# A change to a kernel

A Trainium2 kernel in Tile for eight cores. Each change is traced through the code before it is run; then its result is given, and at the end why.

## The inputs

From the reference program:

~~~python
kernel_name = 'mk_xattn_ffn_d1_seqx_r8_46d296'
~~~

The reference program's inputs, by name, type and shape, before any split over the cores:

~~~text
x: bfloat16 [4, 256, 128]
ctx_1024: bfloat16 [4, 1601, 128]
L0_xattn_Wq: bfloat16 [128, 128]
L0_xattn_bq: bfloat16 [128]
L0_xattn_Wk: bfloat16 [128, 128]
L0_xattn_bk: bfloat16 [128]
L0_xattn_Wv: bfloat16 [128, 128]
L0_xattn_bv: bfloat16 [128]
L0_ffn_router_weight: bfloat16 [8, 128]
L0_ffn_router_bias: bfloat16 [8]
L0_ffn_gate_up_proj: bfloat16 [8, 128, 512]
L0_ffn_gate_up_bias: bfloat16 [8, 512]
L0_ffn_down_proj: bfloat16 [8, 256, 128]
L0_ffn_down_bias: bfloat16 [8, 128]
~~~

## The kernel

This version passes the check below.

~~~python
import math
import concourse.bass as bass
from concourse import mybir
from concourse.masks import make_identity
from concourse.replica_groups import get_cc_xor_peer_info
BF = mybir.dt.bfloat16
F32 = mybir.dt.float32
ALU = mybir.AluOpType
ACT = mybir.ActivationFunctionType
AX = mybir.AxisListType
ET = mybir.EngineType
P = 128
NK = 1601
NB = 13
TAIL = NK - 12 * P
NA = 6
WA = NA * P
WB = NK - WA
E = 8
SCALE = 1.0 / (128.0 ** 0.5)
ALPHA = 1.702
LIMIT = 7.0
CAP = LIMIT / (1.0 + math.exp(-ALPHA * LIMIT))
def input_shard_spec():
    return {
        "x": (("core_a", "core_b"), "hbm", None),
        "ctx_1024": (("core_a", "core_b"), None, None),
    }
def perm(ap):
    return ap.rearrange("p (q t) -> p t q", t=2)
def kernel(tc, ins, outs):
    nc = tc.nc
    ins = {k: v.ap() if hasattr(v, "ap") and callable(v.ap) else v[:] for k, v in ins.items()}
    out = outs[0][:]
    out_v = out.rearrange("b (q t) d -> q b (t d)", t=2)
    with (
        tc.sbuf_pool(name="sb", bufs=1) as sb,
        tc.tile_pool(name="wk", bufs=2) as wk,
        tc.psum_pool(name="pa", bufs=1) as pa,
    ):
        every = sb.tile([P, 4, 2, P], BF, name="every")
        mine = sb.tile([P, P], BF, name="mine")
        engines = {ET.PE, ET.Activation, ET.DVE, ET.Pool, ET.SP}
        with tc.manual_schedule(engines=engines):
            t = loads(tc, nc, ins, sb, every)
        with tc.collective(
            replica_groups=[list(range(8))], shared_outs=[every[:]], sems=1
        ) as cc:
            (recv,) = cc.sems
            with tc.manual_schedule(engines=engines):
                body(tc, nc, t, sb, wk, pa, mine)
            for arm in tc.SwitchCoreId([ET.Pool], n=128):
                rank = arm.logical % 8
                base = arm.logical - rank
                if rank == 0:
                    inc = 2 * sum(
                        bin(get_cc_xor_peer_info(base + r, r).peer_dma_mask).count("1")
                        for r in range(1, 8)
                    )
                    cc.wait_entry_barrier(synchronizes=[every[:]])
                    for t in range(2):
                        nc.gpsimd.tensor_copy(
                            every[0:64, 0, t, :], mine[64 * t : 64 * t + 64, :]
                        )
                    cc.wait_inc(recv, inc, acquire=[every[:]])
                else:
                    info = get_cc_xor_peer_info(arm.logical, rank)
                    b, h = rank // 2, rank % 2
                    for t in range(2):
                        cc.remote_dma(
                            every[64 * h : 64 * h + 64, b, t, :],
                            mine[64 * t : 64 * t + 64, :],
                            remote_sem=recv,
                            pid=info.peer_pid,
                            routing_id=info.peer_routing_id,
                            dma_engine_mask=info.peer_dma_mask,
                        )
            nc.sync.dma_start(out=out_v, in_=every[:].rearrange("p b t d -> p b (t d)"))
class T:
    pass
def loads(tc, nc, ins, sb, every):
    t = T()
    def mk(name, shape, dt=BF):
        x = sb.tile(list(shape), dt, name=name)
        setattr(t, name, x)
        return x
    xt = mk("xt", (P, P))
    xp = mk("xp", (P, P))
    wq = mk("wq", (P, P))
    wkk = mk("wkk", (P, P))
    wv = mk("wv", (P, P))
    cx = [mk(f"cx{i}", (P, 4, P)) for i in range(3)]
    cxt = mk("cxt", (P, P))
    bk = mk("bk", (P, 1))
    bq = mk("bq", (P, 1))
    bvb = mk("bvb", (P, P))
    rw = mk("rw", (8, P))
    rbb = mk("rbb", (P, 8))
    gu = mk("gu", (P, E, 512))
    gub = mk("gub", (P, 256))
    dn = mk("dn", (P, E, 2, P))
    dnb = mk("dnb", (E, P))
    ident = mk("ident", (P, P))
    ctx = ins["ctx_1024"][0]
    cv = ctx[0 : 12 * P, :].rearrange("(p j) d -> p j d", j=12)
    xv = ins["x"][0].rearrange("(p t) d -> t p d", t=2)
    nc.gpsimd.dma_start(out=wkk[:], in_=ins["L0_xattn_Wk"])
    nc.sync.dma_start(out=xt[:], in_=ins["x"][0])
    nc.scalar.dma_start(out=wq[:], in_=ins["L0_xattn_Wq"])
    nc.scalar.preload_act_table_set("natural_log_exp_and_others")
    for i in range(3):
        nc.sync.dma_start(out=cx[i][:], in_=cv[:, 4 * i : 4 * i + 4, :])
    nc.sync.dma_start(out=cxt[0:TAIL, :], in_=ctx[12 * P : NK, :])
    nc.sync.dma_start(out=wv[:], in_=ins["L0_xattn_Wv"])
    zero = mk("zero", (P, 512))
    nc.vector.memset(zero[:], 0.0)
    nc.vector.memset(ident[:], 0.0)
    nc.vector.memset(gub[:], 0.0)
    nc.vector.memset(gub[32:33, :], 1.0)
    epst = mk("epst", (P, 1), F32)
    nc.vector.memset(epst[:], 1e-5)
    vv = mk("vv", (P, NB, P + 1))
    nc.vector.memset(vv[:, :, P : P + 1], 1.0)
    sel8 = mk("sel8", (P, 8), F32)
    nc.vector.memset(sel8[:], 3.0e38)
    nc.gpsimd.affine_select(
        out=ident[:],
        in_=ident[:],
        compare_op=ALU.not_equal,
        fill=1.0,
        base=0,
        pattern=[[-1, P]],
        channel_multiplier=1,
    )
    with nc.allow_non_contiguous_dma(reason="bias columns"):
        nc.gpsimd.dma_start(out=bq[:], in_=ins["L0_xattn_bq"].rearrange("(p o) -> p o", o=1))
        nc.gpsimd.dma_start(out=bk[:], in_=ins["L0_xattn_bk"].rearrange("(p o) -> p o", o=1))
    nc.gpsimd.dma_start(
        out=bvb[:],
        in_=ins["L0_xattn_bv"].rearrange("(o d) -> o d", o=1).to_broadcast([P, P]),
    )
    nc.gpsimd.dma_start(
        out=rbb[:],
        in_=ins["L0_ffn_router_bias"].rearrange("(o d) -> o d", o=1).to_broadcast([P, 8]),
    )
    nc.gpsimd.memset(every[:], 0.0)
    nc.sync.dma_start(out=xp[0:64, :], in_=xv[0])
    nc.sync.dma_start(out=xp[64:128, :], in_=xv[1])
    nc.sync.dma_start(out=rw[:], in_=ins["L0_ffn_router_weight"])
    nc.sync.dma_start(
        out=gub[0:16, :], in_=ins["L0_ffn_gate_up_bias"].rearrange("e (s n) -> (e s) n", n=256)
    )
    nc.sync.dma_start(out=dnb[:], in_=ins["L0_ffn_down_bias"])
    nc.sync.dma_start(out=gu[:], in_=ins["L0_ffn_gate_up_proj"].rearrange("e h n -> h e n"))
    nc.sync.dma_start(
        out=dn[:],
        in_=ins["L0_ffn_down_proj"].rearrange("e (i c) h -> i e c h", c=2),
    )
    mk("pid", (P, P))
    mk("sel", (P, 16))
    return t
def ln_stats(nc, wk, epst, xin, between=lambda: None, after_stats=lambda: None):
    st = wk.tile([P, 6], F32, name="st")
    mv = wk.tile([P, 2], F32, name="mv")
    rs = wk.tile([P, 1], F32, name="rs")
    nc.vector.bn_stats(out=st[:], in_=xin)
    after_stats()
    nc.vector.bn_aggr(out=mv[:], in_=st[:])
    nc.scalar.activation(rs[:], mv[:, 1:2], ACT.Ln, bias=epst)
    between()
    nc.scalar.activation(rs[:], rs[:], ACT.Exp, scale=-0.5)
    return mv, rs
def body(tc, nc, t, sb, wk, pa, mine):
    z, el, rl, l_ps, rwT = attention(tc, nc, t, sb, wk, pa)
    experts(tc, nc, t, sb, wk, pa, mine, z, el, rl, l_ps, rwT)
def bank(pool, name, dt=F32, shape=(P, 512), tag="a", bufs=3):
    return pool.tile(list(shape), dt, name=name, tag=tag, bufs=bufs)
def attention(tc, nc, t, sb, wk, pa):
    ident = t.ident
    vv, cx, zero = t.vv, (t.cx0, t.cx1, t.cx2), t.zero
    def col(name):
        return sb.tile([P, 1], F32, name=name)
    def warm(dst, n, w=P):
        for _ in range(n):
            nc.tensor.matmul(dst[:, 0:w], lhsT=zero[:, 0:P], rhs=zero[:, 0:w], start=True, stop=True)
    rwT = sb.tile([P, 8], BF, name="rwT")
    with tc.psum_pool(name="pe", bufs=1) as pe:
        dmy = pe.tile([P, 512], F32, name="dmy")
        t0 = pe.tile([P, 1024], BF, name="t0")
        t1 = pe.tile([P, 1024], BF, name="t1")
        t2 = pe.tile([P, 1024], BF, name="t2")
        cxT = sb.tile([P, NK], BF, name="cxT")
        def ctx_T(i, tt):
            for j in range(4):
                nc.tensor.transpose(tt[:, j * P : (j + 1) * P], cx[i][:, j, :], ident[:])
            if i == 2:
                nc.tensor.transpose(
                    tt[:, 512 : 512 + TAIL], t.cxt[0:TAIL, :], ident[0:TAIL, 0:TAIL]
                )
        def ctx_E(eng, i, tt):
            w = 512 if i < 2 else 512 + TAIL
            eng(cxT[:, 512 * i : 512 * i + w], tt[:, 0:w])
        def v_block(i):
            v_ps = bank(pa, f"v_ps{i}", F32, (P, 4, P))
            m = 4 if i < 3 else 1
            n = P if i < 3 else TAIL
            for j in range(m):
                k = 4 * i + j
                nc.tensor.matmul(
                    v_ps[0:n, j, :],
                    lhsT=cxT[:, k * P : k * P + n],
                    rhs=t.wv[:],
                    start=True,
                    stop=True,
                )
            return lambda: nc.scalar.copy(vv[0:n, 4 * i : 4 * i + m, 0:P], v_ps[0:n, 0:m, :])
        warm(dmy, 5, 512)
        wq_ps = bank(pa, "wq_ps", BF)
        wk_ps = bank(pa, "wk_ps", BF)
        nc.tensor.transpose(wq_ps[:, 0:P], t.wq[:], ident[:])
        nc.tensor.transpose(wk_ps[:, 0:P], t.wkk[:], ident[:])
        wqT = sb.tile([P, P], BF, name="wqT")
        wkT = sb.tile([P, P], BF, name="wkT")
        mv1, rs1 = ln_stats(
            nc, wk, t.epst[:], t.xt[:], lambda: nc.scalar.copy(wqT[:], wq_ps[:, 0:P])
        )
        nc.scalar.copy(wkT[:], wk_ps[:, 0:P])
        xn = sb.tile([P, P], BF, name="xn")
        nc.vector.tensor_scalar(xn[:], t.xt[:], mv1[:, 0:1], rs1[:], ALU.subtract, ALU.mult)
        warm(dmy, 2)
        ctx_T(0, t0)
        m_ps = bank(pa, "m_ps")
        nc.tensor.matmul(m_ps[:, 0:P], lhsT=wqT[:], rhs=wkT[:], start=True, stop=True)
        mg = sb.tile([P, P], BF, name="mg")
        nc.scalar.mul(mg[:], m_ps[:, 0:P], SCALE)
        xn_ps = bank(pa, "xn_ps", BF)
        nc.tensor.transpose(xn_ps[:, 0:P], xn[:], ident[:])
        pid = t.pid
        nc.vector.tensor_copy(pid[:].rearrange("p (t q) -> p t q", t=2), perm(ident[:]))
        xnT = sb.tile([P, P], BF, name="xnT")
        nc.vector.tensor_copy(xnT[:], xn_ps[:, 0:P])
        mb_ps = bank(pa, "mb_ps")
        nc.tensor.matmul(mb_ps[:, 0:1], lhsT=wkT[:], rhs=t.bq[:], start=True, stop=True)
        b2 = col("b2")
        nc.scalar.mul(b2[:], mb_ps[:, 0:1], SCALE)
        ctx_E(nc.vector.tensor_copy, 0, t0)
        ctx_T(1, t1)
        q_ps = bank(pa, "q_ps", tag="o", bufs=1)
        nc.tensor.matmul(q_ps[:, 0:P], lhsT=mg[:], rhs=xnT[:], start=True, stop=True)
        qT = sb.tile([P, P], BF, name="qT")
        nc.vector.tensor_scalar(qT[:], q_ps[:, 0:P], b2[:], None, ALU.add)
        nc.tensor.matmul(mb_ps[:, 1:2], lhsT=wqT[:], rhs=t.bk[:], start=True, stop=True)
        g = sb.tile([P, 1], BF, name="g")
        nc.scalar.mul(g[:], mb_ps[:, 1:2], SCALE)
        bqs = sb.tile([P, 1], BF, name="bqs")
        nc.scalar.mul(bqs[:], t.bq[:], SCALE)
        ctx_E(nc.scalar.copy, 1, t1)
        ctx_T(2, t2)
        ctx_E(nc.vector.tensor_copy, 2, t2)
        v_block(0)()
        nc.tensor.matmul(q_ps[:, 256:257], lhsT=xnT[:], rhs=g[:], start=True, stop=False)
        nc.tensor.matmul(
            q_ps[:, 256:257], lhsT=bqs[:].to_broadcast([P, P]), rhs=t.bk[:], start=False, stop=True
        )
        cp, cm = col("cp"), col("cm")
        nc.vector.tensor_scalar(cp[:], q_ps[:, 256:257], 100.0, None, ALU.add)
        nc.vector.tensor_scalar(cm[:], q_ps[:, 256:257], -100.0, None, ALU.add)
    with tc.psum_pool(name="ps", bufs=1, reuse_waits="tile") as ps:
        s_a = ps.tile([P, 1024], F32, name="s_a", tag="s", bufs=2)
        s_b = ps.tile([P, 1024], F32, name="s_b", tag="s", bufs=2)
        def score(tt, o, lo, hi):
            nc.tensor.matmul(
                tt[:, o : o + hi - lo], lhsT=qT[:], rhs=cxT[:, lo:hi], start=True, stop=True
            )
        score(s_a, 0, 0, 512)
        score(s_a, 512, 512, WA)
        v_block(1)()
        score(s_b, 0, WA, WA + 512)
        score(s_b, 512, WA + 512, NK)
        nmA, negA = col("nmA"), col("negA")
        nc.vector.tensor_reduce(out=nmA[:], in_=s_a[:, 0:WA], axis=AX.X, op=ALU.max, negate=True)
        nc.vector.tensor_scalar(negA[:], nmA[:], cp[:], cm[:], ALU.min, ALU.max)
        v_block(2)()
        v_block(3)()
        nc.tensor.matmul(
            q_ps[:, 400:408], lhsT=t.rw[:], rhs=ident[0:8, 0:8], start=True, stop=True
        )
        nc.scalar.copy(rwT[:], q_ps[:, 400:408])
        xb = sb.tile([P, P], F32, name="xb")
        nc.gpsimd.tensor_tensor(out=xb[:], in0=t.xp[:], in1=t.bvb[:], op=ALU.add)
        pr = sb.tile([P, NK], BF, name="pr")
        lowA, low, fA = col("lowA"), col("low"), col("fA")
        nc.scalar.activation(pr[:, 0:512], s_a[:, 0:512], ACT.Exp, bias=negA[:])
        nc.scalar.activation(lowA[:], cp[:], ACT.Exp, bias=negA[:], scale=-1.0)
        nc.scalar.activation(pr[:, 512:WA], s_a[:, 512:WA], ACT.Exp, bias=negA[:])
        nmB, negm = col("nmB"), col("negm")
        nc.vector.tensor_reduce(out=nmB[:], in_=s_b[:, 0:WB], axis=AX.X, op=ALU.max, negate=True)
        nc.vector.tensor_scalar(negm[:], nmB[:], negA[:], cm[:], ALU.min, ALU.max)
        pT = sb.tile([P, NB, P], BF, name="pT")
        p_ps = {}
        def clampP(lo, hi, lw):
            nc.vector.tensor_scalar(pr[:, lo:hi], pr[:, lo:hi], 1.0, lw[:], ALU.min, ALU.max)
        def p_T(a, b, idt):
            tt = bank(pa, f"p_ps{a}", BF, (P, 4, P))
            p_ps[a] = tt
            for j in range(a, b):
                n = P if j < 12 else TAIL
                nc.tensor.transpose(tt[0:n, j - a, :], pr[:, j * P : j * P + n], idt[:])
        def p_E(eng, a, b):
            n = TAIL if a == 12 else P
            eng(pT[0:n, a:b, :], p_ps[a][0:n, 0 : b - a, :])
        o_ps = bank(pa, "o_ps", tag="o", bufs=1)
        def o_mm(a, b, off, start):
            for j in range(a, b):
                n = P if j < 12 else TAIL
                nc.tensor.matmul(
                    o_ps[:, off : off + P + 1],
                    lhsT=pT[0:n, j, :],
                    rhs=vv[0:n, j, :],
                    start=(start and j == a),
                    stop=(j == NA - 1 or j == NB - 1),
                )
        def fill(n, w=P):
            warm(o_ps[:, 256:384], n, w)
        clampP(0, 512, lowA)
        fill(10)
        p_T(0, 4, ident)
        clampP(512, WA, lowA)
        p_T(4, 6, ident)
        nc.scalar.activation(fA[:], negA[:], ACT.Exp, bias=negm[:], scale=-1.0)
        nc.scalar.activation(pr[:, WA : WA + 512], s_b[:, 0:512], ACT.Exp, bias=negm[:])
        nc.gpsimd.tensor_tensor(out=low[:], in0=lowA[:], in1=fA[:], op=ALU.mult)
        p_E(nc.vector.tensor_copy, 0, 4)
        nc.scalar.activation(pr[:, WA + 512 : NK], s_b[:, 512:WB], ACT.Exp, bias=negm[:])
        p_E(nc.scalar.copy, 4, 6)
        fill(3)
        o_mm(0, 4, 0, True)
        clampP(WA, WA + 512, low)
        p_T(6, 10, pid)
        clampP(WA + 512, NK, low)
        o_mm(4, 6, 0, False)
        dfA = sb.tile([P, P], BF, name="dfA")
        nc.vector.tensor_scalar(dfA[:], pid[:], fA[:], None, ALU.mult)
        p_T(10, 12, pid)
        p_T(12, 13, pid)
        oa = sb.tile([P, P + 1], BF, name="oa")
        nc.scalar.copy(oa[:], o_ps[:, 0 : P + 1])
        p_E(nc.vector.tensor_copy, 6, 10)
        p_E(nc.scalar.copy, 10, 12)
        p_E(nc.vector.tensor_copy, 12, 13)
        fill(3)
        nc.tensor.matmul(
            o_ps[:, 256 : 256 + P + 1], lhsT=dfA[:], rhs=oa[:], start=True, stop=False
        )
        o_mm(6, 13, 256, False)
        z = sb.tile([P, P], F32, name="z")
        el = col("el")
        l_ps = o_ps[:, 256 + P : 257 + P]
        nc.vector.scalar_tensor_tensor(
            z[:], xb[:], l_ps, o_ps[:, 256 : 256 + P], ALU.mult, ALU.add
        )
        rl = col("rl")
        nc.vector.tensor_scalar(el[:], l_ps, l_ps, 1e-5, ALU.mult, ALU.mult)
    return z, el, rl, l_ps, rwT
def experts(tc, nc, t, sb, wk, pa, mine, z, el, rl, l_ps, rwT):
    ident, gu, gub, dn, dnb, sel = t.ident, t.gu, t.gub, t.dn, t.dnb, t.sel
    nc.gpsimd.tensor_copy(sel[:], ident[:, 0:16])
    nc.gpsimd.memset(sel[32:33, :].rearrange("p (e s) -> p e s", s=2)[:, :, 1:2], 1.0)
    mv2, rs2 = ln_stats(nc, wk, el[:], z[:], after_stats=lambda: nc.vector.reciprocal(rl[:], l_ps))
    x2 = sb.tile([P, P], F32, name="x2")
    nc.gpsimd.tensor_tensor(out=x2[:], in0=z[:], in1=rl[:].to_broadcast([P, P]), op=ALU.mult)
    nc.scalar.preload_act_table_set("silu_and_others")
    hn = sb.tile([P, P], BF, name="hn")
    nc.vector.tensor_scalar(hn[:], z[:], mv2[:, 0:1], rs2[:], ALU.subtract, ALU.mult)
    with tc.psum_pool(name="pm", bufs=1, reuse_waits="tile") as pm:
        G, U = {}, {}
        def gu_bias(g, half):
            tile_of, tag = ((G, "G"), (U, "U"))[half]
            gt = tile_of[g] = pm.tile([P, 2, 2, P], F32, name=tag, tag=tag, bufs=2)
            for c in range(2):
                nc.tensor.matmul(
                    gt[:, :, c, :],
                    lhsT=gub[:].rearrange("p (i c) -> p c i", c=2)[:, c, :],
                    rhs=sel[:]
                    .rearrange("p (e s) -> p s e", s=2)[:, half, 2 * g : 2 * g + 2]
                    .unsqueeze(2)
                    .to_broadcast([P, 2, P]),
                    start=(c == 0),
                    stop=False,
                    skip_group_check=True,
                )
        def gu_mm(g, half):
            gt = (G, U)[half][g]
            for k in range(2):
                w = gu[:, 2 * g + k, 256 * half : 256 * half + 256].rearrange(
                    "p (i c) -> p c i", c=2
                )
                for c in range(2):
                    nc.tensor.matmul(
                        gt[:, k, c, :],
                        lhsT=w[:, c, :],
                        rhs=hT[:],
                        start=False,
                        stop=(k == 1 and c == 1),
                        skip_group_check=True,
                    )
        acc_ps = bank(pa, "acc_ps", tag="o", bufs=1)
        hT_ps = bank(pa, "hT_ps", BF)
        for g in range(2):
            for half in range(2):
                gu_bias(g, half)
        for _ in range(8):
            nc.tensor.matmul(
                acc_ps[:, 384:512], lhsT=t.zero[:, 0:P], rhs=t.zero[:, 0:P], start=True, stop=True
            )
        nc.tensor.transpose(hT_ps[:, 0:P], hn[:], ident[:])
        hT = sb.tile([P, P], BF, name="hT")
        nc.vector.tensor_copy(hT[:], hT_ps[:, 0:P])
        lg_ps = bank(pa, "lg_ps")
        nc.tensor.matmul(lg_ps[:, 0:8], lhsT=hT[:], rhs=rwT[:], start=True, stop=True)
        gu_mm(0, 0)
        gu_mm(0, 1)
        gu_mm(1, 0)
        gu_mm(1, 1)
        wr = sb.tile([P, 8], F32, name="wr")
        wrb = sb.tile([P, 8], BF, name="wrb")
        lg = sb.tile([P, 8], F32, name="lg")
        top = sb.tile([P, 8], F32, name="top")
        mk = sb.tile([P, 8], F32, name="mk")
        zz = sb.tile([P, 8], F32, name="zz")
        ez = sb.tile([P, 8], F32, name="ez")
        ezm = sb.tile([P, 8], F32, name="ezm")
        se = sb.tile([P, 1], F32, name="se")
        rse = sb.tile([P, 1], F32, name="rse")
        th = sb.tile([P, 8], F32, name="th")
        om = sb.tile([P, 8], F32, name="om")
        op = sb.tile([P, 8], F32, name="op")
        rom = sb.tile([P, 8], F32, name="rom")
        def router_a():
            nc.vector.tensor_tensor(lg[:], lg_ps[:, 0:8], t.rbb[:], ALU.add)
            nc.vector.max(top[:], lg[:])
            nc.vector.tensor_scalar(zz[:], lg[:], top[:, 0:1], None, ALU.subtract)
            nc.vector.tensor_copy(t.sel8[:, 0:2], top[:, 0:2])
        def router_b():
            nc.scalar.activation(th[:], zz[:], ACT.Tanh, scale=0.5)
            nc.gpsimd.tensor_scalar(om[:], th[:], -1.0, 1.0, ALU.mult, ALU.add)
            nc.gpsimd.tensor_scalar(op[:], th[:], 1.0, None, ALU.add)
        def router_m():
            nc.vector.match_replace(mk[:], t.sel8[:], lg[:], 3.2e38)
            nc.gpsimd.tensor_scalar(mk[:], mk[:], 3.1e38, None, ALU.is_ge)
        def router_c():
            nc.vector.reciprocal(rom[:], om[:])
            nc.gpsimd.tensor_tensor(out=ez[:], in0=op[:], in1=rom[:], op=ALU.mult)
            nc.gpsimd.tensor_tensor(out=ezm[:], in0=ez[:], in1=mk[:], op=ALU.mult)
        def router_d():
            nc.vector.tensor_reduce(out=se[:], in_=ez[:], axis=AX.X, op=ALU.add)
        def router_e():
            nc.vector.reciprocal(rse[:], se[:])
            nc.gpsimd.tensor_tensor(
                out=wr[:], in0=ezm[:], in1=rse[:].to_broadcast([P, 8]), op=ALU.mult
            )
            nc.gpsimd.tensor_copy(wrb[:], wr[:])
        sg, up, y = {}, {}, {}
        def silu(g):
            sg[g] = wk.tile([P, 2, 2, P], BF, name="sg", bufs=4)
            nc.scalar.activation(sg[g][:], G[g][:], ACT.Silu, scale=ALPHA)
        def upcopy(g):
            up[g] = wk.tile([P, 2, 2, P], BF, name="up", bufs=4)
            nc.scalar.copy(up[g][:], U[g][:])
        def upclip(g):
            src = up.get(g)
            if src is None:
                up[g] = wk.tile([P, 2, 2, P], BF, name="up", bufs=4)
                src = U[g]
            nc.vector.tensor_scalar(up[g][:], src[:], LIMIT + 1, 1 - LIMIT, ALU.min, ALU.max)
        def glu(g):
            nc.vector.tensor_scalar(sg[g][:], sg[g][:], ALPHA * CAP, 1.0 / ALPHA, ALU.min, ALU.mult)
        def act(g, eng=nc.vector):
            eng.tensor_tensor(out=up[g][:], in0=up[g][:], in1=sg[g][:], op=ALU.mult)
        def down(g, dst=None):
            if dst is None:
                y[g] = bank(pa, f"y{g}", F32, (P, 4, P))
            for k in range(2):
                for c in range(2):
                    nc.tensor.matmul(
                        y[g][:, k, :] if dst is None else dst,
                        lhsT=up[g][:, k, c, :],
                        rhs=dn[:, 2 * g + k, c, :],
                        start=(c == 0 and dst is None),
                        stop=(c == 1 and (dst is None or k == 1)),
                        skip_group_check=dst is not None,
                    )
        yw = sb.tile([P, 6, P], BF, name="yw")
        def scale_y(e):
            nc.scalar.mul(yw[:, e, :], y[e // 2][:, e % 2, :], wr[:, e : e + 1])
        def add_y(e):
            nc.tensor.matmul(
                acc_ps[:, 0:P],
                lhsT=ident[:],
                rhs=yw[:, e, :],
                start=False,
                stop=False,
                skip_group_check=True,
            )
        wb = sb.tile([P, 2, P], BF, name="wb")
        wT = sb.tile([8, P], BF, name="wT")
        def spread():
            w_ps = bank(pa, "w_ps", F32, (P, 4, P))
            for k in range(2):
                nc.tensor.matmul(
                    w_ps[:, k, :],
                    lhsT=wrb[:, 6 + k : 7 + k].to_broadcast([P, P]),
                    rhs=ident[:],
                    start=True,
                    stop=True,
                )
            nc.tensor.matmul(w_ps[0:8, 2, :], lhsT=wrb[:], rhs=ident[:], start=True, stop=True)
            nc.scalar.copy(wb[:], w_ps[:, 0:2, :])
            nc.scalar.copy(wT[:], w_ps[0:8, 2, :])
        def down_bias():
            nc.tensor.matmul(
                acc_ps[:, 0:P],
                lhsT=wT[:],
                rhs=dnb[:],
                start=True,
                stop=False,
                skip_group_check=True,
            )
        silu(0)
        router_a()
        router_b()
        upclip(0)
        router_m()
        silu(1)
        upcopy(1)
        router_c()
        glu(0)
        glu(1)
        for g in (2, 3):
            for half in range(2):
                gu_bias(g, half)
                gu_mm(g, half)
        act(0)
        silu(2)
        upclip(1)
        act(1, nc.gpsimd)
        router_d()
        silu(3)
        down(0)
        upcopy(3)
        router_e()
        upclip(2)
        spread()
        scale_y(0)
        scale_y(1)
        glu(2)
        glu(3)
        act(2)
        down(1)
        down_bias()
        upclip(3)
        scale_y(2)
        scale_y(3)
        down(2)
        nc.vector.tensor_tensor(
            sg[3][:],
            sg[3][:],
            wb[:].unsqueeze(2).to_broadcast([P, 2, 2, P]),
            ALU.mult,
        )
        for e in range(4):
            add_y(e)
        nc.vector.scalar_tensor_tensor(
            x2[:], y[2][:, 0, :], wr[:, 4:5], x2[:], ALU.mult, ALU.add
        )
        act(3)
        nc.vector.scalar_tensor_tensor(
            x2[:], y[2][:, 1, :], wr[:, 5:6], x2[:], ALU.mult, ALU.add
        )
        down(3, acc_ps[:, 0:P])
        nc.vector.tensor_tensor(mine[:], acc_ps[:, 0:P], x2[:], ALU.add)
~~~

## The check

Each version is built for the chip and then run in the instruction-level simulator with its race detector on. The run must end, and the outputs must be finite and agree with the reference within bounds. A version can fail by a data race, a semaphore race, a deadlock, NaN or inf, wrong values, a read of memory that it has not written, or a refusal by the build. The simulator fills memory that was never written with NaN and refuses most reads of bytes that still belong to an earlier tile. Tile gives a tile its slot at its first write; tiles of one tag take their slots in the order in which the code first writes them, while other ready work may be reordered; a deadlock over slots is found when the kernel is built.

## Change 1, to the kernel above

~~~diff
--- before.py
+++ after.py
@@ -106,7 +106,7 @@
     xv = ins["x"][0].rearrange("(p t) d -> t p d", t=2)
     nc.gpsimd.dma_start(out=wkk[:], in_=ins["L0_xattn_Wk"])
     nc.sync.dma_start(out=xt[:], in_=ins["x"][0])
-    nc.scalar.dma_start(out=wq[:], in_=ins["L0_xattn_Wq"])
+    nc.sync.dma_start(out=wq[:], in_=ins["L0_xattn_Wq"])
     nc.scalar.preload_act_table_set("natural_log_exp_and_others")
     for i in range(3):
         nc.sync.dma_start(out=cx[i][:], in_=cv[:, 4 * i : 4 * i + 4, :])
@@ -190,8 +190,8 @@
         t1 = pe.tile([P, 1024], BF, name="t1")
         t2 = pe.tile([P, 1024], BF, name="t2")
         cxT = sb.tile([P, NK], BF, name="cxT")
-        def ctx_T(i, tt):
-            for j in range(4):
+        def ctx_T(i, tt, lo=0, hi=4):
+            for j in range(lo, hi):
                 nc.tensor.transpose(tt[:, j * P : (j + 1) * P], cx[i][:, j, :], ident[:])
             if i == 2:
                 nc.tensor.transpose(
@@ -200,20 +200,6 @@
         def ctx_E(eng, i, tt):
             w = 512 if i < 2 else 512 + TAIL
             eng(cxT[:, 512 * i : 512 * i + w], tt[:, 0:w])
-        def v_block(i):
-            v_ps = bank(pa, f"v_ps{i}", F32, (P, 4, P))
-            m = 4 if i < 3 else 1
-            n = P if i < 3 else TAIL
-            for j in range(m):
-                k = 4 * i + j
-                nc.tensor.matmul(
-                    v_ps[0:n, j, :],
-                    lhsT=cxT[:, k * P : k * P + n],
-                    rhs=t.wv[:],
-                    start=True,
-                    stop=True,
-                )
-            return lambda: nc.scalar.copy(vv[0:n, 4 * i : 4 * i + m, 0:P], v_ps[0:n, 0:m, :])
         warm(dmy, 5, 512)
         wq_ps = bank(pa, "wq_ps", BF)
         wk_ps = bank(pa, "wk_ps", BF)
@@ -222,8 +208,9 @@
         wqT = sb.tile([P, P], BF, name="wqT")
         wkT = sb.tile([P, P], BF, name="wkT")
         mv1, rs1 = ln_stats(
-            nc, wk, t.epst[:], t.xt[:], lambda: nc.scalar.copy(wqT[:], wq_ps[:, 0:P])
-        )
+            nc, wk, t.epst[:], t.xt[:]
+        )
+        nc.scalar.copy(wqT[:], wq_ps[:, 0:P])
         nc.scalar.copy(wkT[:], wk_ps[:, 0:P])
         xn = sb.tile([P, P], BF, name="xn")
         nc.vector.tensor_scalar(xn[:], t.xt[:], mv1[:, 0:1], rs1[:], ALU.subtract, ALU.mult)
@@ -241,23 +228,23 @@
         nc.vector.tensor_copy(xnT[:], xn_ps[:, 0:P])
         mb_ps = bank(pa, "mb_ps")
         nc.tensor.matmul(mb_ps[:, 0:1], lhsT=wkT[:], rhs=t.bq[:], start=True, stop=True)
+        bqs = sb.tile([P, 1], BF, name="bqs")
+        nc.scalar.mul(bqs[:], t.bq[:], SCALE)
         b2 = col("b2")
         nc.scalar.mul(b2[:], mb_ps[:, 0:1], SCALE)
         ctx_E(nc.vector.tensor_copy, 0, t0)
-        ctx_T(1, t1)
+        ctx_T(1, t1, 0, 2)
         q_ps = bank(pa, "q_ps", tag="o", bufs=1)
         nc.tensor.matmul(q_ps[:, 0:P], lhsT=mg[:], rhs=xnT[:], start=True, stop=True)
         qT = sb.tile([P, P], BF, name="qT")
         nc.vector.tensor_scalar(qT[:], q_ps[:, 0:P], b2[:], None, ALU.add)
+        ctx_T(1, t1, 2, 4)
         nc.tensor.matmul(mb_ps[:, 1:2], lhsT=wqT[:], rhs=t.bk[:], start=True, stop=True)
         g = sb.tile([P, 1], BF, name="g")
         nc.scalar.mul(g[:], mb_ps[:, 1:2], SCALE)
-        bqs = sb.tile([P, 1], BF, name="bqs")
-        nc.scalar.mul(bqs[:], t.bq[:], SCALE)
         ctx_E(nc.scalar.copy, 1, t1)
         ctx_T(2, t2)
         ctx_E(nc.vector.tensor_copy, 2, t2)
-        v_block(0)()
         nc.tensor.matmul(q_ps[:, 256:257], lhsT=xnT[:], rhs=g[:], start=True, stop=False)
         nc.tensor.matmul(
             q_ps[:, 256:257], lhsT=bqs[:].to_broadcast([P, P]), rhs=t.bk[:], start=False, stop=True
@@ -268,12 +255,27 @@
     with tc.psum_pool(name="ps", bufs=1, reuse_waits="tile") as ps:
         s_a = ps.tile([P, 1024], F32, name="s_a", tag="s", bufs=2)
         s_b = ps.tile([P, 1024], F32, name="s_b", tag="s", bufs=2)
+        def v_block(i):
+            v_ps = bank(pa, f"v_ps{i}", F32, (P, 4, P))
+            m = 4 if i < 3 else 1
+            n = P if i < 3 else TAIL
+            for j in range(m):
+                k = 4 * i + j
+                nc.tensor.matmul(
+                    v_ps[0:n, j, :],
+                    lhsT=cxT[:, k * P : k * P + n],
+                    rhs=t.wv[:],
+                    start=True,
+                    stop=True,
+                )
+            return lambda: nc.scalar.copy(vv[0:n, 4 * i : 4 * i + m, 0:P], v_ps[0:n, 0:m, :])
         def score(tt, o, lo, hi):
             nc.tensor.matmul(
                 tt[:, o : o + hi - lo], lhsT=qT[:], rhs=cxT[:, lo:hi], start=True, stop=True
             )
         score(s_a, 0, 0, 512)
         score(s_a, 512, 512, WA)
+        v_block(0)()
         v_block(1)()
         score(s_b, 0, WA, WA + 512)
         score(s_b, 512, WA + 512, NK)
@@ -281,11 +283,10 @@
         nc.vector.tensor_reduce(out=nmA[:], in_=s_a[:, 0:WA], axis=AX.X, op=ALU.max, negate=True)
         nc.vector.tensor_scalar(negA[:], nmA[:], cp[:], cm[:], ALU.min, ALU.max)
         v_block(2)()
-        v_block(3)()
+        v_ev3 = v_block(3)
         nc.tensor.matmul(
             q_ps[:, 400:408], lhsT=t.rw[:], rhs=ident[0:8, 0:8], start=True, stop=True
         )
-        nc.scalar.copy(rwT[:], q_ps[:, 400:408])
         xb = sb.tile([P, P], F32, name="xb")
         nc.gpsimd.tensor_tensor(out=xb[:], in0=t.xp[:], in1=t.bvb[:], op=ALU.add)
         pr = sb.tile([P, NK], BF, name="pr")
@@ -306,58 +307,57 @@
             for j in range(a, b):
                 n = P if j < 12 else TAIL
                 nc.tensor.transpose(tt[0:n, j - a, :], pr[:, j * P : j * P + n], idt[:])
-        def p_E(eng, a, b):
-            n = TAIL if a == 12 else P
-            eng(pT[0:n, a:b, :], p_ps[a][0:n, 0 : b - a, :])
+        def p_E(eng, a, b, n=P):
+            a0 = a if a in p_ps else 10
+            eng(pT[0:n, a:b, :], p_ps[a0][0:n, a - a0 : b - a0, :])
         o_ps = bank(pa, "o_ps", tag="o", bufs=1)
-        def o_mm(a, b, off, start):
+        oA_ps = ps.tile([P, 1024], F32, name="oA_ps", tag="s", bufs=2)
+        def o_mm(a, b, dst, start, stop):
             for j in range(a, b):
                 n = P if j < 12 else TAIL
                 nc.tensor.matmul(
-                    o_ps[:, off : off + P + 1],
+                    dst[:, 0 : P + 1],
                     lhsT=pT[0:n, j, :],
                     rhs=vv[0:n, j, :],
                     start=(start and j == a),
-                    stop=(j == NA - 1 or j == NB - 1),
+                    stop=(stop and j == b - 1),
                 )
-        def fill(n, w=P):
-            warm(o_ps[:, 256:384], n, w)
         clampP(0, 512, lowA)
-        fill(10)
+        warm(o_ps[:, 256:384], 10)
         p_T(0, 4, ident)
         clampP(512, WA, lowA)
         p_T(4, 6, ident)
         nc.scalar.activation(fA[:], negA[:], ACT.Exp, bias=negm[:], scale=-1.0)
         nc.scalar.activation(pr[:, WA : WA + 512], s_b[:, 0:512], ACT.Exp, bias=negm[:])
         nc.gpsimd.tensor_tensor(out=low[:], in0=lowA[:], in1=fA[:], op=ALU.mult)
-        p_E(nc.vector.tensor_copy, 0, 4)
+        dfA = sb.tile([P, P], BF, name="dfA")
+        nc.gpsimd.tensor_tensor(
+            out=dfA[:], in0=pid[:], in1=fA[:].to_broadcast([P, P]), op=ALU.mult
+        )
         nc.scalar.activation(pr[:, WA + 512 : NK], s_b[:, 512:WB], ACT.Exp, bias=negm[:])
-        p_E(nc.scalar.copy, 4, 6)
-        fill(3)
-        o_mm(0, 4, 0, True)
+        warm(o_ps[:, 256:384], 4)
         clampP(WA, WA + 512, low)
         p_T(6, 10, pid)
+        p_E(nc.scalar.copy, 0, 4)
+        p_E(nc.vector.tensor_copy, 4, 6)
+        o_mm(4, 6, oA_ps, True, False)
         clampP(WA + 512, NK, low)
-        o_mm(4, 6, 0, False)
-        dfA = sb.tile([P, P], BF, name="dfA")
-        nc.vector.tensor_scalar(dfA[:], pid[:], fA[:], None, ALU.mult)
-        p_T(10, 12, pid)
-        p_T(12, 13, pid)
+        v_ev3()
+        p_T(10, 13, pid)
+        o_mm(0, 4, oA_ps, False, True)
+        p_E(nc.vector.tensor_copy, 6, 10)
         oa = sb.tile([P, P + 1], BF, name="oa")
-        nc.scalar.copy(oa[:], o_ps[:, 0 : P + 1])
-        p_E(nc.vector.tensor_copy, 6, 10)
-        p_E(nc.scalar.copy, 10, 12)
-        p_E(nc.vector.tensor_copy, 12, 13)
-        fill(3)
-        nc.tensor.matmul(
-            o_ps[:, 256 : 256 + P + 1], lhsT=dfA[:], rhs=oa[:], start=True, stop=False
-        )
-        o_mm(6, 13, 256, False)
+        nc.scalar.copy(oa[:], oA_ps[:, 0 : P + 1])
+        nc.scalar.copy(rwT[:], q_ps[:, 400:408])
+        p_E(nc.vector.tensor_copy, 10, 12)
+        p_E(nc.vector.tensor_copy, 12, 13, TAIL)
+        o_mm(6, 13, o_ps, True, False)
+        nc.tensor.matmul(o_ps[:, 0 : P + 1], lhsT=dfA[:], rhs=oa[:], start=False, stop=True)
         z = sb.tile([P, P], F32, name="z")
         el = col("el")
-        l_ps = o_ps[:, 256 + P : 257 + P]
+        l_ps = o_ps[:, P : P + 1]
         nc.vector.scalar_tensor_tensor(
-            z[:], xb[:], l_ps, o_ps[:, 256 : 256 + P], ALU.mult, ALU.add
+            z[:], xb[:], l_ps, o_ps[:, 0:P], ALU.mult, ALU.add
         )
         rl = col("rl")
         nc.vector.tensor_scalar(el[:], l_ps, l_ps, 1e-5, ALU.mult, ALU.mult)
@@ -456,10 +456,8 @@
             nc.vector.tensor_reduce(out=se[:], in_=ez[:], axis=AX.X, op=ALU.add)
         def router_e():
             nc.vector.reciprocal(rse[:], se[:])
-            nc.gpsimd.tensor_tensor(
-                out=wr[:], in0=ezm[:], in1=rse[:].to_broadcast([P, 8]), op=ALU.mult
-            )
-            nc.gpsimd.tensor_copy(wrb[:], wr[:])
+            nc.vector.tensor_scalar(wr[:], ezm[:], rse[:], None, ALU.mult)
+            nc.scalar.copy(wrb[:], wr[:])
         sg, up, y = {}, {}, {}
         def silu(g):
             sg[g] = wk.tile([P, 2, 2, P], BF, name="sg", bufs=4)
@@ -535,45 +533,44 @@
         upcopy(1)
         router_c()
         glu(0)
+        act(0, nc.gpsimd)
         glu(1)
         for g in (2, 3):
             for half in range(2):
                 gu_bias(g, half)
                 gu_mm(g, half)
-        act(0)
         silu(2)
         upclip(1)
-        act(1, nc.gpsimd)
         router_d()
+        router_e()
         silu(3)
-        down(0)
+        act(1)
         upcopy(3)
-        router_e()
         upclip(2)
         spread()
-        scale_y(0)
-        scale_y(1)
+        down(1)
+        down(0)
         glu(2)
         glu(3)
         act(2)
-        down(1)
+        scale_y(2)
+        scale_y(3)
+        scale_y(0)
+        scale_y(1)
+        down(2)
         down_bias()
         upclip(3)
-        scale_y(2)
-        scale_y(3)
-        down(2)
         nc.vector.tensor_tensor(
             sg[3][:],
             sg[3][:],
             wb[:].unsqueeze(2).to_broadcast([P, 2, 2, P]),
             ALU.mult,
         )
-        for e in range(4):
+        for e in (2, 3, 0, 1):
             add_y(e)
-        nc.vector.scalar_tensor_tensor(
-            x2[:], y[2][:, 0, :], wr[:, 4:5], x2[:], ALU.mult, ALU.add
-        )
         act(3)
+        scale_y(4)
+        add_y(4)
         nc.vector.scalar_tensor_tensor(
             x2[:], y[2][:, 1, :], wr[:, 5:6], x2[:], ALU.mult, ALU.add
         )
~~~

### Trace

1. Hunks in order.
 - `wq` load moves from the ACT queue to the SP queue.
 - `ctx_T` gains `lo, hi`. `v_block` moves into the `ps` scope, and its block 0 runs after two scores.
 - The `wqT` copy follows `ln_stats`. `bqs` moves up. `ctx_T(1)` is split 0..2 and 2..4.
 - `v_block(3)` keeps its evacuation as `v_ev3` (tag "a"). The `rwT` copy out of `q_ps` (tag "o", bufs=1) leaves its old place.
 - `p_E` indexes through `a0`. `oA_ps` is a third tile of tag "s" (bufs=2). `o_mm` takes a destination.
 - `fill` becomes `warm(o_ps[:, 256:384], ...)`. `dfA` moves to Pool. Evacuations are reordered, `p_T(10, 13)` is one tile, and the `rwT` copy lands after the `oa` copy.
 - Sums now end in `o_ps[:, 0:129]`.
 - Router: `wr` is made on DVE, `wrb` on ACT.
 - Experts: `act`, `down` and `scale_y` are reordered, and expert 4 goes through `yw`.

2. Loads and transposes. `wq` is still written by a DMA before its transpose. `ctx_T(1, t1, 0, 2)` writes t1 columns 0..255 and the second call 256..511; `ctx_E(nc.scalar.copy, 1, t1)` reads 0..511 after both. For i=2 the default lo=0, hi=4 still adds the 65-column tail. `bqs` reads only `t.bq`. Every byte has a writer first.

3. PSUM space. `pa` holds three banks of tag "a" and one of "o". `pe` holds dmy, t0, t1, t2 at 2 KiB each, four banks. `ps` holds two slots of 1024 fp32, 4 KiB each, four banks. Both phases total eight, and `oA_ps` adds no slot.

4. Tag "s": does `oA_ps` find a free slot? Its first write is `o_mm(4, 6, oA_ps, True, False)`. The readers of `s_a` are the `nmA` reduce and the Exps of 0:512 and 512:768, all written earlier and needing no later PE work. The slot comes free.

5. Tag "a", three slots. First writes run v0, v1, v2, v3, p0, p4, p6, p10. At `p_T(6, 10, pid)` the tiles v3, p0 and p4 all still have unissued readers in the text: `v_ev3()`, `p_E(nc.scalar.copy, 0, 4)`, `p_E(nc.vector.tensor_copy, 4, 6)`. Do these readers need p6? The ACT copy of p0 needs only `p_T(0, 4)`. The DVE copy of p4 sits behind `clampP(WA, WA + 512, low)`, which needs ACT and Pool work. `v_ev3` needs v3 and the ACT work before it. None depends on p6, so this tag by itself forms no cycle.

6. Tag "o", one slot. First writes run q_ps, o_ps, acc_ps. Who still reads `q_ps` when `o_ps` is first written? Before the change the `rwT` copy stood directly after the matmul into `q_ps[:, 400:408]`, ahead of any write of `o_ps`. Now the first write of `o_ps` is `warm(o_ps[:, 256:384], 10)`, before `p_T(0, 4, ident)`. The copy `nc.scalar.copy(rwT[:], q_ps[:, 400:408])` comes much later, after `nc.scalar.copy(oa[:], oA_ps[:, 0 : P + 1])`. The slot of `q_ps` is released only after all its accessors, that copy included.

7. Can the copy run ahead? Its source is ready once the 400:408 matmul ends, so data alone would allow it. However, `body` is called inside `tc.manual_schedule(engines=engines)` with all five engines named, so each engine is taken to keep the written order. ACT is also a strict FIFO queue by the Trainium skill's TensorE page, so once issued in that order nothing overtakes.

8. Follow the queues.
 - PE: matmul into q_ps 400:408; the first of ten warm matmuls into `o_ps`, which needs the "o" slot; then `p_T(0, 4)`, `p_T(4, 6)`, four warms, `p_T(6, 10)`, `o_mm(4, 6, oA_ps, ...)`, `p_T(10, 13)`, `o_mm(0, 4, oA_ps, ...)`.
 - ACT: the five Exps; `p_E(nc.scalar.copy, 0, 4)`, which reads the output of `p_T(0, 4)`; `v_ev3`; the `oa` copy, which reads the output of `o_mm(0, 4)`; then the `rwT` copy.
 - The warm waits for the release of q_ps, which waits for the `rwT` copy. That copy stands behind the p0 copy, which waits for `p_T(0, 4)`, which stands behind the warm on PE. The cycle closes at the first warm and again through `oa`.

9. Is another slot possible for `o_ps`? `bank(pa, "o_ps", tag="o", bufs=1)` and `bank(pa, "q_ps", tag="o", bufs=1)` name the same single slot. No tag "a" bank serves it, and `reuse_waits` is set on `ps`, not on `pa`.

10. Numeric places. `p_ps` keys are 0, 4, 6, 10. `p_E(…, 12, 13, TAIL)` takes a0=10 and slice 2:3 on 65 rows, the rows the last transpose wrote. In `oA_ps`, j=4 starts and j=3 stops. In `o_ps`, j=6 has start=True over 0:129, which clears the bank's bits; the warm columns are not used afterwards, and the `dfA` matmul accumulates with start=False. `l_ps` at column 128 matches `vv`'s ones column. These agree.

11. Pool and DVE operands. `dfA` on Pool reads `pid` and `fA`, both SBUF. `act(0, nc.gpsimd)` reads SBUF tiles after `upclip(0)` and `glu(0)`. `router_e` on DVE uses an SBUF pointer scalar. All are legal for their engines.

12. Experts. Tag "a" order is hT, lg, w, y1, y0, y2. The w copies to `wb` and `wT` precede y2, so a slot is free. `acc_ps` gets `down_bias` with start=True, then add_y of 2, 3, 0, 1, 4, then `down(3)`. Expert 4 is added once through `yw`, expert 5 once through `x2`. `scale_y(4)` reads y2 after `down(2)`. This order holds.

13. Weighing. The numbers and operands check out. What remains is the single slot of tag "o": under the kept engine order the first `o_ps` write and the displaced `rwT` copy wait on each other on every schedule. The forecast is a slot deadlock found at the build; a scheduler free to lift the ACT copy would avoid it.

Verdict before the run: it deadlocks (chance of passing: 6 in 100).

### Result

The version deadlocked.

~~~text
concourse.bass_interp.DeadlockException: Deadlock detected!
Tile o_ps_295 (needed by I-298, InstMatmult from kernel.py::185) is waiting for a slot of tag 'o' of pool 'pa' (bufs=1); all of that tag's slots are held by q_ps_224.
If the tiles on a line above must be live at the same time, raise bufs= for their tag or give some of them another tag.
Core 0, ins I-299, InstMatmult from kernel.py::185 deadlocked waiting for instruction I-298, InstMatmult from kernel.py::185 to start in instruction I-299
Core 0, ins I-300, InstMatmult from kernel.py::185 deadlocked waiting for instruction I-299, InstMatmult from kernel.py::185 to start in instruction I-300
Core 0, ins I-309, InstMatmult from kernel.py::309 deadlocked waiting for instruction I-307, InstMatmult from kernels/tile_own_b
~~~

## Trying a fix

Steps 6 to 8 found this fault. I-298, the first `warm` matmul into `o_ps_295`, waits for tag 'o' (bufs=1), held by `q_ps_224`; I-299 and I-300 queue behind it. The displaced `rwT` copy must read `q_ps` before ACT waits for later PE work.

~~~diff
--- before.py
+++ after.py
@@ -288,4 +288,5 @@
             q_ps[:, 400:408], lhsT=t.rw[:], rhs=ident[0:8, 0:8], start=True, stop=True
         )
+        nc.scalar.copy(rwT[:], q_ps[:, 400:408])
         xb = sb.tile([P, P], F32, name="xb")
         nc.gpsimd.tensor_tensor(out=xb[:], in0=t.xp[:], in1=t.bvb[:], op=ALU.add)
@@ -349,5 +350,4 @@
         oa = sb.tile([P, P + 1], BF, name="oa")
         nc.scalar.copy(oa[:], oA_ps[:, 0 : P + 1])
-        nc.scalar.copy(rwT[:], q_ps[:, 400:408])
         p_E(nc.vector.tensor_copy, 10, 12)
         p_E(nc.vector.tensor_copy, 12, 13, TAIL)
~~~

The `rwT` copy now needs only the 400:408 matmul and earlier ACT work, so `q_ps` is released before `o_ps` is needed. No bank is added. The remaining risk is a fault hidden so far, above all at `p_T(6, 10)`, where v3, p0 and p4 are evacuated later in the text. The p0 copy needs no p6, so that slot should come free. The reordered expert tiles also count out, so a pass is likely. Chance of passing: 88 in 100.

The patched version passed the check.

The run confirms that, with the `rwT` copy back directly after its matmul, the build ends and the check passes; the patched version was not run on a chip. The patch cures the fault. It gives up the late place of that copy, so ACT again waits for the matmul into `q_ps[:, 400:408]` before the Exps. Any place on ACT before `p_E(nc.scalar.copy, 0, 4)` would also avoid this loop. No hunk was tested alone.

## Why change 1 failed

In Tile a tile's slot is freed only after its last accessor, and under the manual schedule each engine keeps its written order. A last reader may therefore not stand behind work that needs instructions queued after the first write of the next tile that needs its slot. With `bufs=1` in `bank(pa, "q_ps", tag="o", bufs=1)`, the next tile of the tag needs that very slot. Before the change, the copy directly after its matmul, ahead of the Exp into `pr[:, 0:512]` on ACT, released it in time.

On a chip. The build stops while the instructions are being ordered, so no program exists and nothing reaches a chip.

The trace in hindsight. The forecast of a slot deadlock was right, and steps 6 and 8 found the loop that the slot line bears out.

Step 8 is false in one count: "the five Exps". From the Exp into `pr[:, 0:512]` on, ACT issues six before the p0 copy: `pr[:, 0:512]`, `lowA`, `pr[:, 512:WA]`, `fA`, `pr[:, WA : WA + 512]` and `pr[:, WA + 512 : NK]`. The loop does not depend on it.

Step 7 rested on a reading of `manual_schedule` ("is taken to keep the written order"). The deadlock supports it and answers the doubt in step 13 about a scheduler free to lift the ACT copy. The slot and sum checks of steps 4, 5, 10 and 12 fit the patched version, which keeps all the lines that they examine and passes. No second fault appeared.

To carry over. When the last reader or writer of a tile is moved later under a manual schedule, find the next tile that needs its slot and check that the moved instruction does not stand, on its engine, behind work that needs instructions queued after that next tile's first write.
